# A change to a kernel

A Trainium2 kernel in Tile. Each change is traced through the code before it is run; then its result is given, and at the end why.

## The inputs

The reference program's inputs, by name, type and shape:

~~~text
L0_attn_x: float32 [16, 512, 128]
L0_attn_ln1_w: float32 [4, 128]
L0_attn_ln1_b: float32 [4, 128]
L0_attn_attn_w: float32 [4, 128, 384]
L0_attn_attn_b: float32 [4, 384]
L0_attn_aproj_w: float32 [4, 128, 128]
L0_attn_aproj_b: float32 [4, 128]
L0_attn_ln2_w: float32 [4, 128]
L0_attn_ln2_b: float32 [4, 128]
L0_attn_fc_w: float32 [4, 128, 512]
L0_attn_fc_b: float32 [4, 512]
L0_attn_mproj_w: float32 [4, 512, 128]
L0_attn_mproj_b: float32 [4, 128]
L0_ffn_router_w: float32 [8, 128]
L0_ffn_w_gate: float32 [8, 128, 256]
L0_ffn_w_up: float32 [8, 128, 256]
L0_ffn_w_down: float32 [8, 256, 128]
L1_attn_W_qkv: float32 [128, 3072]
L1_attn_W_out: float32 [1024, 128]
L1_ffn_router_weight: float32 [32, 128]
L1_ffn_router_bias: float32 [32]
L1_ffn_gate_w: float32 [32, 64, 128]
L1_ffn_up_w: float32 [32, 64, 128]
L1_ffn_down_w: float32 [32, 128, 64]
L1_ffn_shared_gate_w: float32 [128, 128]
L1_ffn_shared_up_w: float32 [128, 128]
L1_ffn_shared_down_w: float32 [128, 128]
~~~

## The kernel

This version passes the check below.

~~~python
import math
from contextlib import ExitStack
import numpy as np
import concourse.bass as bass
import concourse.tile as tile
from concourse import mybir
from concourse._compat import with_exitstack
F32 = mybir.dt.float32
BF16 = mybir.dt.bfloat16
AF = mybir.ActivationFunctionType
ALU = mybir.AluOpType
AX = mybir.AxisListType
P = 128
NB = 16
S = 512
NBLK = S // P
L = 4
NE0, HID0, K0 = 8, 256, 2
NE1, K1, NG, KG = 32, 4, 4, 2
NCH = 8
DH = 64
EPS = 1e-5
BIG = 1e30
MAGIC = 12582912.0
TWO_PI_BELOW = 6.283185
STEPS_M, STEPS_0, STEPS_1 = 41, 13, 21
LAG = 5
C_DHT, C_CEN, C_ID, C_TURN, C_TURN0, C_DESC, C_MEAN, C_MEAN0, C_G = 0, 128, 256, 384, 512, 640, 672, 673, 674
C_END = C_G + S
V_AB, V_FB, V_LN1W, V_LN1B, V_PB, V_LN2W, V_LN2B, V_MB, V_END = 0, 3, 7, 8, 9, 10, 11, 12, 13
W_QKV, W_PROJ, W_FC, W_MP, W_END = 0, 3, 4, 8, 12
B_Q, B_K, B_O, B_END = 0, 1, 2, 3
SWAP = [(i + 16) % 32 for i in range(32)]
@with_exitstack
def recurrent_kernel(ctx: ExitStack, tc: tile.TileContext, a, out):
    nc = tc.nc
    const = ctx.enter_context(tc.tile_pool(name="const", bufs=1))
    dram = ctx.enter_context(tc.tile_pool(name="dram", bufs=1, space=bass.MemoryType.DRAM))
    wl = ctx.enter_context(tc.tile_pool(name="wl", bufs=L))
    wf = ctx.enter_context(tc.tile_pool(name="wf", bufs=1))
    small = ctx.enter_context(tc.tile_pool(name="small", bufs=4))
    cst = const.tile([P, C_END], F32, name="cst")
    nc.sync.dma_start(cst, a["cst"])
    rw0 = const.tile([P, NE0], F32, name="rw0")
    nc.sync.dma_start(rw0, a["rw0"])
    vec = const.tile([P, L, V_END], F32, name="vec")
    nc.sync.dma_start(vec, a["vec"])
    lw = []
    for l in range(L):
        t = wl.tile([P, W_END, P], F32, tag="lw", name=f"lw{l}")
        nc.sync.dma_start(t, a["lw"][l])
        lw.append(t)
    rw1 = const.tile([P, NE1], F32, name="rw1")
    nc.sync.dma_start(rw1, a["rw1"])
    rb1 = const.tile([P, NE1], F32, name="rb1")
    nc.sync.dma_start(rb1, a["rb1"])
    msk = const.tile([P, 2 * P], F32, name="msk")
    nc.sync.dma_start(msk, a["msk"])
    idb = const.tile([P, P], BF16, name="idb")
    nc.sync.dma_start(idb, a["idb"])
    sel0 = const.tile([3 * NE0, NE0 * P], BF16, name="sel0")
    nc.sync.dma_start(sel0, a["sel0"])
    sel1 = const.tile([3 * NE1, NE1 * DH], BF16, name="sel1")
    nc.sync.dma_start(sel1, a["sel"])
    dht = cst[:, C_DHT : C_DHT + P]
    centre = cst[:, C_CEN : C_CEN + P]
    ident = cst[:, C_ID : C_ID + P]
    mean_col = cst[:, C_MEAN : C_MEAN + 1]
    basis = cst[:, C_TURN : C_TURN + P]
    basis0 = cst[:, C_TURN0 : C_TURN0 + P]
    mean_col0 = cst[:, C_MEAN0 : C_MEAN0 + 1]
    filt = cst[:, C_G : C_G + S]
    def desc(n):
        return cst[:, C_DESC + 32 - n : C_DESC + 32]
    nhalf = const.tile([P, NBLK], F32, name="nhalf")
    nc.gpsimd.memset(nhalf, -0.5)
    x1, xn1, g1 = (
        [dram.tile([P, S], F32, name=f"{n}_{b}", tag=f"{n}_{b}") for b in range(NB)] for n in ("x1", "xn1", "g1")
    )
    bias = const.tile([P, L, 10], F32, name="bias")
    turned = const.tile([P, L, 2], F32, name="turned")
    def fold(l, pa, pc, pool):
        w, v = lw[l], vec[:, l, :]
        pb = pa(f"pb{l}")
        for j in range(3):
            nc.tensor.matmul(
                pb[:, j : j + 1], lhsT=w[:, W_QKV + j, :], rhs=v[:, V_LN1B : V_LN1B + 1], start=True, stop=True
            )
        for j in range(4):
            nc.tensor.matmul(
                pb[:, 3 + j : 4 + j], lhsT=w[:, W_FC + j, :], rhs=v[:, V_LN2B : V_LN2B + 1], start=True, stop=True
            )
        for j, c in enumerate((V_PB, V_MB)):
            nc.tensor.matmul(pb[:, 8 + j : 9 + j], lhsT=basis, rhs=v[:, c : c + 1], start=True, stop=True)
        nc.vector.tensor_add(bias[:, l, :7], pb[:, :7], v[:, V_AB : V_AB + 7])
        nc.vector.tensor_copy(turned[:, l, :], pb[:, 8:10])
        nc.vector.tensor_scalar(bias[:, l, 7:], bias[:, l, :3], 1.0 / (2.0 * math.pi), 0.25, ALU.mult, ALU.add)
        for first, n, c in ((W_QKV, 3, V_LN1W), (W_FC, 4, V_LN2W)):
            blk = w[:, first : first + n, :]
            nc.vector.tensor_scalar_mul(blk, blk, v[:, c : c + 1])
            pw = pc(f"pw{l}{n}")
            nc.tensor.matmul(pw[:, : n * P], lhsT=basis0, rhs=blk.rearrange("p j m -> p (j m)"), start=True, stop=True)
            nc.vector.tensor_copy(blk.rearrange("p j m -> p (j m)"), pw[:, : n * P])
        tr = pool.tile([P, 5, P], F32, tag="wt", name=f"wt{l}")
        trf = tr.rearrange("p j m -> p (j m)")
        pt = pa(f"pt{l}")
        nc.tensor.matmul(pt[:, :P], lhsT=w[:, W_PROJ, :], rhs=dht, start=True, stop=True)
        nc.scalar.copy(trf[:, :P], pt[:, :P])
        pt = pc(f"pm{l}")
        for j in range(4):
            nc.tensor.transpose(pt[:, j * P : (j + 1) * P], w[:, W_MP + j, :], ident)
        nc.scalar.copy(trf[:, P:], pt)
        for j0, n, first in ((0, 1, W_PROJ), (1, 4, W_MP)):
            pt = pa(f"pu{l}{n}")
            for j in range(n):
                nc.tensor.matmul(pt[:, j * P : (j + 1) * P], lhsT=tr[:, j0 + j, :], rhs=basis, start=True, stop=True)
            nc.vector.tensor_copy(w[:, first : first + n, :].rearrange("p j m -> p (j m)"), pt[:, : n * P])
    def norm(src, dst, sq, bank, name, xs=None):
        if xs is not None:
            xc = bank(f"xc_{name}")
            nc.tensor.matmul(xc, lhsT=centre, rhs=src, start=True, stop=True)
            nc.scalar.activation(sq, xc, AF.Square)
            nc.scalar.copy(xs, xc)
        else:
            nc.scalar.activation(sq, src, AF.Square)
        pv = bank(f"pv_{name}")
        for k in range(NBLK):
            nc.tensor.matmul(
                pv[:, k : k + 1],
                lhsT=sq[:, k * P : (k + 1) * P],
                rhs=mean_col if xs is not None else mean_col0,
                start=True,
                stop=True,
            )
        yield
        ve = small.tile([P, NBLK], F32, tag="ve", name=f"ve_{name}")
        nc.vector.tensor_scalar_add(ve, pv[:, :NBLK], EPS)
        rs = small.tile([P, NBLK], F32, tag="rs", name=f"rs_{name}")
        nc.gpsimd.tensor_tensor(rs, in0=ve, in1=nhalf, op=ALU.pow)
        bc = bank(f"bc_{name}")
        for k in range(NBLK):
            nc.tensor.matmul(
                bc[:, k * P : (k + 1) * P],
                lhsT=rs[:, k : k + 1].to_broadcast([P, P]),
                rhs=ident,
                start=True,
                stop=True,
            )
        nc.vector.tensor_mul(dst, bc, src if xs is None else xs)
        yield
    def first_max(dst, work, ng, n, name):
        m = small.tile([P, ng], F32, tag="tkm", name=f"m_{name}")
        nc.vector.tensor_reduce(m, work, axis=AX.X, op=ALU.max)
        c = small.tile([P, ng, n], F32, tag="tkc", name=f"c_{name}")
        nc.vector.tensor_tensor(c, work, m.unsqueeze(2).to_broadcast([P, ng, n]), op=ALU.is_equal)
        nc.vector.tensor_tensor(c, c, desc(n).unsqueeze(1).to_broadcast([P, ng, n]), op=ALU.mult)
        cm = small.tile([P, ng], F32, tag="tkn", name=f"cm_{name}")
        nc.vector.tensor_reduce(cm, c, axis=AX.X, op=ALU.max)
        nc.vector.tensor_tensor(dst, c, cm.unsqueeze(2).to_broadcast([P, ng, n]), op=ALU.is_equal)
        return m
    def drop(work, oh):
        nc.vector.scalar_tensor_tensor(work, in0=oh, scalar=-3.0e38, in1=work, op0=ALU.mult, op1=ALU.add)
    def top_k(mask, work, ng, n, k, name):
        first_max(mask, work, ng, n, f"{name}0")
        last = mask
        for i in range(1, k):
            drop(work, last)
            last = small.tile([P, ng, n], F32, tag="tko", name=f"oh_{name}{i}")
            first_max(last, work, ng, n, f"{name}{i}")
            nc.vector.tensor_add(mask, mask, last)
    def to_rows(gates, n, pool, bank, tag, name):
        parts = small.tile([P, NBLK, 3, n], BF16, tag=f"gp{n}", name=f"gp_{name}", bufs=2)
        nc.vector.tensor_copy(parts[:, :, 0, :], gates)
        nc.vector.tensor_sub(gates, gates, parts[:, :, 0, :])
        nc.vector.tensor_copy(parts[:, :, 1, :], gates)
        nc.vector.tensor_sub(parts[:, :, 2, :], gates, parts[:, :, 1, :])
        gt = pool.tile([3 * n, S], BF16, tag=tag, name=f"gt_{name}", bufs=2)
        pg = bank(f"pt_{name}", BF16)
        for k in range(NBLK):
            nc.tensor.transpose(
                pg[: 3 * n, k * P : (k + 1) * P], parts[:, k, :, :].rearrange("p c e -> p (c e)"), idb
            )
        nc.scalar.copy(gt, pg[: 3 * n, :])
        return gt
    def ffn0(b, pool, ps, given):
        name = f"e{b}"
        x = pool.tile([P, S], F32, tag="x", name=f"x_{name}", bufs=2)
        nc.sync.dma_start(x, a["xT"][:, b * S : (b + 1) * S])
        xn = pool.tile([P, S], F32, tag="xn", name=f"xn_{name}", bufs=2)
        sq = pool.tile([P, S], F32, tag="h", name=f"sq_{name}", bufs=3)
        xs = pool.tile([P, S], F32, tag="h", name=f"xs_{name}", bufs=3)
        yield from norm(x, xn, sq, ps["b"], name, xs)
        pz = ps["b"](f"pz_{name}")
        nc.tensor.matmul(pz, lhsT=basis, rhs=xn, start=True, stop=True)
        z = pool.tile([P, S], F32, tag="z", name=f"z_{name}", bufs=4)
        nc.scalar.copy(z, pz)
        given[b] = [z, None]
        pl = ps["b"](f"pl_{name}")
        for k in range(NBLK):
            nc.tensor.matmul(
                pl[:, k * NE0 : (k + 1) * NE0], lhsT=xn[:, k * P : (k + 1) * P], rhs=rw0, start=True, stop=True
            )
        plv = pl[:, : NBLK * NE0].rearrange("p (k e) -> p k e", e=NE0)
        work = small.tile([P, NBLK, NE0], F32, tag="wk0", name=f"wk_{name}", bufs=1)
        nc.vector.tensor_copy(work, plv)
        sg = small.tile([P, NBLK, NE0], F32, tag="sg0", name=f"sg_{name}", bufs=1)
        nc.scalar.activation(sg, work, AF.Sigmoid)
        mask = small.tile([P, NBLK, NE0], F32, tag="mk0", name=f"mk_{name}", bufs=1)
        top_k(mask, work, NBLK, NE0, K0, f"{name}tk")
        yield
        nc.vector.tensor_mul(sg, sg, mask)
        den = small.tile([P, NBLK], F32, tag="den", name=f"den_{name}")
        nc.vector.tensor_reduce(den, sg, axis=AX.X, op=ALU.add)
        nc.vector.tensor_scalar_add(den, den, 1e-10)
        nc.vector.reciprocal(den, den)
        nc.vector.tensor_tensor(sg, sg, den.unsqueeze(2).to_broadcast([P, NBLK, NE0]), op=ALU.mult)
        gt = to_rows(sg, NE0, pool, ps["b"], "gt0", name)
        yield
        acc = ps["acc"](f"acc_{name}")
        for e in range(NE0):
            w = wf.tile([P, 6, P], F32, tag="ew0", name=f"w_{name}{e}", bufs=3)
            nc.sync.dma_start(w, a["ew0"][e])
            gb = ps["b"](f"gb_{name}{e}")
            nc.tensor.matmul(gb, lhsT=sel0[:, e * P : (e + 1) * P], rhs=gt, start=True, stop=True)
            xg = pool.tile([P, S], F32, tag="xg", name=f"xg_{name}{e}", bufs=2)
            nc.vector.tensor_mul(xg, gb, xn)
            for c in range(HID0 // P):
                pg = ps["g"](f"pg_{name}{e}{c}")
                nc.tensor.matmul(pg, lhsT=w[:, c, :], rhs=xn, start=True, stop=True)
                pu = ps["u"](f"pu_{name}{e}{c}")
                nc.tensor.matmul(pu, lhsT=w[:, 2 + c, :], rhs=xg, start=True, stop=True)
                h = pool.tile([P, S], F32, tag="h", name=f"h_{name}{e}{c}", bufs=3)
                nc.scalar.activation(h, pg, AF.Silu)
                nc.vector.tensor_mul(h, pu, h)
                nc.tensor.matmul(
                    acc,
                    lhsT=w[:, 4 + c, :],
                    rhs=h,
                    start=(e == 0 and c == 0),
                    stop=(e == NE0 - 1 and c == HID0 // P - 1),
                )
            yield
        g0 = pool.tile([P, S], F32, tag="g0", name=f"g0_{name}", bufs=3)
        nc.scalar.activation(g0, acc, AF.Silu)
        given[b][1] = g0
        yield
    def route1(xn, pool, bank, name):
        pl = bank(f"pl_{name}")
        for k in range(NBLK):
            nc.tensor.matmul(
                pl[:, k * NE1 : (k + 1) * NE1], lhsT=xn[:, k * P : (k + 1) * P], rhs=rw1, start=True, stop=True
            )
        shape = [P, NBLK, NE1]
        sc = small.tile(shape, F32, tag="sc1", name=f"sc_{name}", bufs=1)
        nc.scalar.activation(sc, pl[:, : NBLK * NE1].rearrange("p (k e) -> p k e", e=NE1), AF.Sigmoid)
        sfc = small.tile(shape, F32, tag="sf1", name=f"sfc_{name}", bufs=1)
        nc.vector.tensor_tensor(sfc, sc, rb1.unsqueeze(1).to_broadcast(shape), op=ALU.add)
        gv = sfc.rearrange("p k (g i) -> p (k g) i", g=NG)
        n8 = NE1 // NG
        oh = small.tile([P, NBLK * NG, n8], F32, tag="oh1", name=f"oh_{name}", bufs=1)
        m1 = first_max(oh, gv, NBLK * NG, n8, f"{name}ga")
        rest = small.tile([P, NBLK * NG, n8], F32, tag="re1", name=f"re_{name}", bufs=1)
        nc.vector.scalar_tensor_tensor(rest, in0=oh, scalar=-3.0e38, in1=gv, op0=ALU.mult, op1=ALU.add)
        gs = small.tile([P, NBLK, NG], F32, tag="gs1", name=f"gs_{name}", bufs=1)
        gsf = gs.rearrange("p k g -> p (k g)")
        nc.vector.tensor_reduce(gsf, rest, axis=AX.X, op=ALU.max)
        nc.vector.tensor_add(gsf, gsf, m1)
        yield
        gm = small.tile([P, NBLK, NG], F32, tag="gm1", name=f"gm_{name}", bufs=1)
        top_k(gm, gs, NBLK, NG, KG, f"{name}gb")
        nc.vector.tensor_tensor(
            gv, gv, gm.rearrange("p k g -> p (k g)").unsqueeze(2).to_broadcast([P, NBLK * NG, n8]), op=ALU.mult
        )
        mask = small.tile(shape, F32, tag="mk1", name=f"mk_{name}", bufs=1)
        top_k(mask, sfc, NBLK, NE1, K1, f"{name}ge")
        nc.vector.tensor_mul(sc, sc, mask)
        den = small.tile([P, NBLK], F32, tag="den", name=f"den_{name}")
        nc.vector.tensor_reduce(den, sc, axis=AX.X, op=ALU.add)
        nc.vector.tensor_scalar_add(den, den, 1e-20)
        nc.vector.reciprocal(den, den)
        nc.vector.tensor_scalar_mul(den, den, 2.5)
        nc.vector.tensor_tensor(sc, sc, den.unsqueeze(2).to_broadcast(shape), op=ALU.mult)
        gt = to_rows(sc, NE1, pool, bank, "gt1", name)
        yield
        return gt
    def ffn1(b, pool, ps):
        name = f"m{b}"
        x = pool.tile([P, S], F32, tag="x", name=f"x_{name}", bufs=2)
        nc.sync.dma_start(x, x1[b])
        xn = pool.tile([P, S], F32, tag="xm", name=f"xn_{name}", bufs=2)
        sq = pool.tile([P, S], F32, tag="h", name=f"sq_{name}", bufs=3)
        xs = pool.tile([P, S], F32, tag="h", name=f"xs_{name}", bufs=3)
        yield from norm(x, xn, sq, ps["b"], name, xs)
        nc.sync.dma_start(xn1[b], xn)
        gt = yield from route1(xn, pool, ps["b"], name)
        acc = ps["acc"](f"acc_{name}")
        for c in range(NE1 // 2 + 1):
            shared = c == NE1 // 2
            w = wf.tile([P, 3, P], F32, tag="ew1", name=f"w_{name}{c}", bufs=4)
            nc.sync.dma_start(w, a["ew1"][c])
            pg = ps["g"](f"pg_{name}{c}")
            nc.tensor.matmul(pg, lhsT=w[:, 0, :], rhs=xn, start=True, stop=True)
            pu = ps["u"](f"pu_{name}{c}")
            nc.tensor.matmul(pu, lhsT=w[:, 1, :], rhs=xn, start=True, stop=True)
            h = pool.tile([P, S], F32, tag="h", name=f"h_{name}{c}", bufs=3)
            nc.scalar.activation(h, pg, AF.Silu)
            nc.vector.tensor_mul(h, pu, h)
            if not shared:
                gb = ps["b"](f"gb_{name}{c}")
                nc.tensor.matmul(gb, lhsT=sel1[:, c * P : (c + 1) * P], rhs=gt, start=True, stop=True)
                nc.vector.tensor_mul(h, gb, h)
            nc.tensor.matmul(acc, lhsT=w[:, 2, :], rhs=h, start=(c == 0), stop=shared)
            yield
        g = pool.tile([P, S], F32, tag="x", name=f"g_{name}", bufs=2)
        nc.scalar.activation(g, acc, AF.Silu)
        nc.sync.dma_start(g1[b], g)
        yield
    def mixer_layer(l, s, big, A, bank, pool, name):
        w = lw[l]
        qkv = big.rearrange("p (i c) t -> p i c t", c=4)
        sq, h, z = big[:, 1, :], big[:, 9, :], big[:, 0, :]
        yield from norm(s, h, sq, bank, f"{name}a")
        raw, turns = qkv[:, :, 0, :], qkv[:, :, 3, :]
        for i in range(3):
            pq = bank(f"pq_{name}{i}")
            nc.tensor.matmul(pq, lhsT=w[:, W_QKV + i, :], rhs=h, start=True, stop=True)
            nc.scalar.activation(qkv[:, i, 0, :], pq, AF.Identity, bias=bias[:, l, i : i + 1])
            nc.sync.dma_start(qkv[8:, i, 2, :], qkv[: P - 8, i, 0, :])
            nc.sync.dma_start(qkv[:8, i, 2, :], qkv[P - 8 :, i, 0, :])
            nc.scalar.activation(
                qkv[:, i, 3, :], pq, AF.Identity, bias=bias[:, l, 7 + i : 8 + i], scale=1.0 / (2.0 * math.pi)
            )
            nc.gpsimd.memset(qkv[:, i, 1, 0:1], 0.0)
            d = (qkv[:, i, 0, 1:S], qkv[:, i, 0, 0 : S - 1])
            nc.gpsimd.tensor_sub(qkv[:, i, 1, 1:S], *(d if i == 2 else d[::-1]))
        yield
        n = A[:, 0:3, :]
        nc.vector.tensor_scalar_add(n, turns, MAGIC)
        nc.vector.scalar_tensor_tensor(turns, in0=n, scalar=-MAGIC, in1=turns, op0=ALU.add, op1=ALU.subtract)
        for i in range(3):
            nc.scalar.activation(
                qkv[:, i, 3, :], qkv[:, i, 3, :], AF.Sin, scale=TWO_PI_BELOW if i == 1 else -TWO_PI_BELOW
            )
        yield
        q, k, vv = (qkv[:, i, :, :] for i in range(3))
        g = pool.tile([P, S], F32, tag="g", name=f"g_{name}", bufs=2)
        nc.gpsimd.tensor_mul(A[:, 3, :], q[:, 0, :], k[:, 3, :])
        for i, op in ((1, "add"), (2, "sub"), (3, "sub")):
            nc.gpsimd.tensor_mul(g, q[:, i, :], k[:, 3 - i, :])
            getattr(nc.gpsimd, f"tensor_{op}")(A[:, 3, :], A[:, 3, :], g)
        def pairs(m):
            pr = pool.tile([P, 4, S], F32, tag="pr", name=f"pr_{name}{m}", bufs=2)
            if m == 0:
                nc.vector.tensor_mul(pr, q, k)
                nc.vector.tensor_sub(pr[:, 0:2, :], pr[:, 0:2, :], pr[:, 2:4, :])
            else:
                if m == 1:
                    parts = ((slice(0, 4, 2), slice(1, 4, 2)), (slice(1, 4, 2), slice(0, 4, 2)))
                else:
                    parts = ((slice(0, 2), slice(2, 4)), (slice(2, 4), slice(0, 2)))
                for j, (i0, i1) in enumerate(parts):
                    nc.vector.tensor_mul(pr[:, 2 * j : 2 * j + 2, :], q[:, i0, :], k[:, i1, :])
                nc.vector.tensor_add(pr[:, 0:2, :], pr[:, 0:2, :], pr[:, 2:4, :])
            return pr[:, 0, :], pr[:, 1, :]
        p0, p1 = pairs(0)
        nc.vector.tensor_sub(A[:, 0, :], p0, p1)
        p0, p1 = pairs(1)
        nc.vector.tensor_add(A[:, 1, :], p0, p1)
        p0, p1 = pairs(2)
        nc.vector.tensor_sub(A[:, 2, :], p1, p0)
        nc.vector.tensor_mul(A, A, vv)
        nc.vector.tensor_add(A[:, 0:2, :], A[:, 0:2, :], A[:, 2:4, :])
        yield
        py = bank(f"py_{name}")
        for i in range(2):
            nc.tensor.matmul(py, lhsT=dht, rhs=A[:, i, :], start=(i == 0), stop=(i == 1))
        nc.vector.tensor_mul(z, py, filt)
        po = bank(f"po_{name}")
        nc.tensor.matmul(po, lhsT=w[:, W_PROJ, :], rhs=z, start=True, stop=True)
        s1 = pool.tile([P, S], F32, tag="s", name=f"s1_{name}", bufs=5)
        nc.vector.scalar_tensor_tensor(
            s1, in0=po, scalar=turned[:, l, 0:1], in1=s, op0=ALU.add, op1=ALU.add
        )
        yield
        yield from norm(s1, h, sq, bank, f"{name}b")
        hid = A
        for j in range(4):
            pf = bank(f"pf_{name}{j}")
            nc.tensor.matmul(pf, lhsT=w[:, W_FC + j, :], rhs=h, start=True, stop=True)
            nc.scalar.activation(hid[:, j, :], pf, AF.Gelu, bias=bias[:, l, 3 + j : 4 + j])
        yield
        pm = bank(f"pm_{name}")
        for j in range(4):
            nc.tensor.matmul(pm, lhsT=w[:, W_MP + j, :], rhs=hid[:, j, :], start=(j == 0), stop=(j == 3))
        s2 = pool.tile([P, S], F32, tag="s", name=f"s2_{name}", bufs=5)
        nc.vector.scalar_tensor_tensor(
            s2, in0=pm, scalar=turned[:, l, 1:2], in1=s1, op0=ALU.add, op1=ALU.add
        )
        yield
        return s2
    def mixer_stream(seqs, pool, bank, p, given):
        for b in seqs:
            name = f"f{b}"
            while b not in given:
                yield
            s = given[b][0]
            for l in range(L):
                big = pool.tile([P, 12, S], F32, tag=f"big{p}", name=f"big_{name}l{l}")
                A = pool.tile([P, 4, S], F32, tag=f"A{p}", name=f"A_{name}l{l}")
                s = yield from mixer_layer(l, s, big, A, bank, pool, f"{name}l{l}")
            while given[b][1] is None:
                yield
            x = pool.tile([P, S], F32, tag="xe", name=f"x_{name}", bufs=2)
            nc.sync.dma_start(x, a["xT"][:, b * S : (b + 1) * S])
            g0 = given[b][1]
            pn = bank(f"pn_{name}")
            nc.tensor.matmul(pn, lhsT=basis, rhs=s, start=True, stop=True)
            nc.vector.tensor_mul(g0, pn, g0)
            nc.gpsimd.tensor_add(x, x, g0)
            nc.sync.dma_start(x1[b], x)
            yield
    with (
        tc.tile_pool(name="first", bufs=1) as pool,
        tc.tile_pool(name="psum1", bufs=1, space=bass.MemoryType.PSUM) as psum,
    ):
        def banks(tag, n=1):
            return lambda name, dtype=F32: psum.tile([P, S], dtype, tag=tag, name=name, bufs=n)
        mb = [banks(f"m{p}") for p in range(2)]
        for l in range(L):
            fold(l, mb[0], mb[1], pool)
        ps = {t: banks(t, n) for t, n in (("b", 1), ("g", 2), ("u", 2), ("acc", 1))}
        given = {}
        def steps(gens):
            for g in gens:
                yield from g
        mixers = [mixer_stream(range(p, NB, 2), pool, mb[p], p, given) for p in range(2)]
        for _ in steps(ffn0(b, pool, ps, given) for b in range(2)):
            pass
        def experts():
            for b in range(2, NB + 2):
                if b < NB:
                    yield from ffn0(b, pool, ps, given)
                if b >= 4:
                    yield from ffn1(b - 4, pool, ps)
        feed, due = experts(), 0.0
        for turn in range(STEPS_M * NB // 2 + LAG):
            pair = turn // STEPS_M
            rate = ((STEPS_0 if pair < 7 else 0) + (STEPS_1 if pair else 0)) / STEPS_M
            for p in range(2):
                if 0 <= turn - p * LAG < STEPS_M * NB // 2:
                    next(mixers[p])
                due += rate
                while due >= 1.0:
                    next(feed, None)
                    due -= 1.0
        for _ in feed:
            pass
        for _ in steps(ffn1(b, pool, ps) for b in range(NB - 2, NB)):
            pass
    aw = []
    for i in range(2):
        t = wl.tile([P, NCH // 2, B_END, P], F32, tag="lw", name=f"aw{i}")
        nc.sync.dma_start(t, a["aw"][i])
        aw.append(t)
    wv = wl.tile([P, NCH * P], F32, tag="lw", name="wv")
    nc.sync.dma_start(wv, a["wv"])
    def rope(w, xn, tabs, dst, pool, ps, name):
        pa = ps["pa"](f"pa_{name}")
        nc.tensor.matmul(pa, lhsT=w, rhs=xn, start=True, stop=True)
        t = pool.tile([P, S], F32, tag="t", name=f"t_{name}", bufs=3)
        nc.vector.stream_shuffle(t, pa, SWAP)
        nc.vector.tensor_mul(dst, pa, tabs[0])
        nc.gpsimd.tensor_mul(t, t, tabs[1])
        nc.gpsimd.tensor_add(dst, dst, t)
    def values(xn, h, pool, ps, name):
        v = pool.tile([P, NBLK, S], F32, tag="v", name=f"v_{name}{h}", bufs=2)
        for i in range(NBLK):
            pv = ps["pa"](f"pv_{name}{i}{h}")
            nc.tensor.matmul(
                pv, lhsT=xn[:, i * P : (i + 1) * P], rhs=wv[:, h * S : (h + 1) * S], start=True, stop=True
            )
            nc.scalar.copy(v[:, i, :], pv)
        return v
    def attention(b, rtab, pool, ps, name):
        xn = pool.tile([P, S], F32, tag="xn", name=f"xn_{name}", bufs=3)
        nc.sync.dma_start(xn, xn1[b])
        g = pool.tile([P, S], F32, tag="g", name=f"g_{name}", bufs=3)
        nc.sync.dma_start(g, g1[b])
        x = pool.tile([P, S], F32, tag="x", name=f"x_{name}", bufs=3)
        nc.sync.dma_start(x, x1[b])
        acc = ps["acc"](f"acc_{name}")
        for c in range(NCH):
            if c % 4 == 0:
                v = values(xn, c // 4, pool, ps, name)
            w = aw[c // 4][:, c % 4, :, :]
            cn = f"{name}c{c}"
            q = pool.tile([P, S], F32, tag="q", name=f"q_{cn}", bufs=2)
            rope(w[:, B_Q, :], xn, (rtab[:, 0, :], rtab[:, 1, :]), q, pool, ps, f"{cn}q")
            k = pool.tile([P, S], F32, tag="k", name=f"k_{cn}", bufs=2)
            rope(w[:, B_K, :], xn, (rtab[:, 2, :], rtab[:, 3, :]), k, pool, ps, f"{cn}k")
            po = ps["po"](f"po_{cn}")
            for j in range(NBLK // 2):
                jn = f"{cn}j{j}"
                scs = [ps["ps"](f"sc_{jn}h{hd}") for hd in range(2)]
                pe = pool.tile([P, 2, 2, 256], F32, tag="pe", name=f"pe_{jn}", bufs=3)
                nm = small.tile([P, 2, 2], F32, tag="nm", name=f"nm_{jn}")
                sm = small.tile([P, 2, 2], F32, tag="sm", name=f"sm_{jn}")
                for i in range(2):
                    wd = 2 * j + i
                    lo = 0 if wd else P
                    for hd in range(2):
                        r = slice(hd * DH, (hd + 1) * DH)
                        nc.tensor.matmul(
                            scs[hd][:, i * 256 + lo : (i + 1) * 256],
                            lhsT=q[r, wd * P : (wd + 1) * P],
                            rhs=k[r, (wd - 1) * P + lo : (wd + 1) * P],
                            start=True,
                            stop=True,
                        )
                for hd in range(2):
                    for i in range(2):
                        lo = 0 if 2 * j + i else P
                        nc.vector.tensor_tensor_reduce(
                            pe[:, hd, i, lo:],
                            scs[hd][:, i * 256 + lo : (i + 1) * 256],
                            msk[:, lo:],
                            1.0,
                            3.0e38,
                            ALU.add,
                            ALU.min,
                            nm[:, hd, i : i + 1],
                        )
                        nc.scalar.activation(
                            pe[:, hd, i, lo:],
                            pe[:, hd, i, lo:],
                            AF.Exp,
                            bias=nm[:, hd, i : i + 1],
                            scale=-1.0,
                            accum_out=sm[:, hd, i : i + 1],
                        )
                nc.vector.reciprocal(sm, sm)
                for hd in range(2):
                    for i in range(2):
                        lo = 0 if 2 * j + i else P
                        nc.gpsimd.tensor_scalar(
                            pe[:, hd, i, lo:], pe[:, hd, i, lo:], sm[:, hd, i : i + 1], 1.0, ALU.mult, ALU.mult
                        )
                first = 1 if j == 0 else 0
                ptss = []
                for hd in range(2):
                    pt = ps["pt"](f"pt_{jn}h{hd}")
                    for t in range(first, 4):
                        nc.tensor.transpose(
                            pt[:, t * P : (t + 1) * P], pe[:, hd, t // 2, (t % 2) * P : (t % 2 + 1) * P], ident
                        )
                    pts = pool.tile([P, 4, P], F32, tag="pts", name=f"pts_{jn}h{hd}", bufs=4)
                    dst = pts.rearrange("p t k -> p (t k)")[:, first * P :]
                    if hd:
                        nc.vector.tensor_copy(dst, pt[:, first * P :])
                    else:
                        nc.scalar.copy(dst, pt[:, first * P :])
                    ptss.append(pts)
                for i in range(2):
                    wd = 2 * j + i
                    for t in range(0 if wd else 1, 2):
                        for hd in range(2):
                            nc.tensor.matmul(
                                po[hd * DH : (hd + 1) * DH, wd * P : (wd + 1) * P],
                                lhsT=v[:, wd - 1 + t, c % 4 * P + hd * DH : c % 4 * P + (hd + 1) * DH],
                                rhs=ptss[hd][:, 2 * i + t, :],
                                start=(t == 0 or wd == 0),
                                stop=(t == 1),
                            )
            oc = pool.tile([P, S], F32, tag="oc", name=f"oc_{cn}", bufs=2)
            nc.scalar.copy(oc, po)
            nc.tensor.matmul(acc, lhsT=w[:, B_O, :], rhs=oc, start=(c == 0), stop=(c == NCH - 1))
        nc.vector.tensor_mul(g, acc, g)
        nc.gpsimd.tensor_add(g, g, x)
        nc.sync.dma_start(out[:, b * S : (b + 1) * S], g)
    with (
        tc.tile_pool(name="second", bufs=1) as pool,
        tc.tile_pool(name="psum2", bufs=1, space=bass.MemoryType.PSUM) as psum,
    ):
        ps = {
            tag: (lambda name, tag=tag, n=n: psum.tile([P, S], F32, tag=tag, name=name, bufs=n))
            for tag, n in (("pa", 2), ("ps", 2), ("pt", 2), ("po", 1), ("acc", 1))
        }
        rtab = pool.tile([P, 4, S], F32, name="rtab")
        nc.scalar.dma_start(rtab, a["rope"])
        for b in range(NB):
            attention(b, rtab, pool, ps, f"a{b}")
def _constants():
    import ml_dtypes
    h, d = np.arange(P) // 8, np.arange(P) % 8
    ang = 2.0 * np.pi * (np.outer(h, h) / 16.0 + np.outer(d, d) / 8.0)
    dht = np.cos(ang) + np.sin(ang)
    ks, kh, kd = np.fft.fftfreq(S), np.fft.fftfreq(16)[h], np.fft.fftfreq(8)[d]
    km = np.sqrt(ks[None, :] ** 2 + kh[:, None] ** 2 + kd[:, None] ** 2 + 1e-10)
    real = np.cos(np.arctan(np.log(km + 1e-10)))
    lam, t = np.arange(S) / S, np.arange(S) * 0.1
    mod = np.sin(t + lam) * np.cos(t - 2.0 * lam + 0.5 * lam**2)
    filt = real * (1.0 + 0.1 * mod)[None, :] / P
    cst = np.zeros((P, C_END), np.float64)
    cst[:, C_DHT : C_DHT + P] = dht
    cst[:, C_CEN : C_CEN + P] = np.eye(P) - 1.0 / P
    cst[:, C_ID : C_ID + P] = np.eye(P)
    cst[:, C_DESC : C_DESC + 32] = np.arange(32, 0, -1)
    r = np.full(P, -1.0 / np.sqrt(P))
    r[0] += 1.0
    turn = np.eye(P) - 2.0 * np.outer(r, r) / (r @ r)
    cst[:, C_TURN : C_TURN + P] = turn
    cst[:, C_TURN0 + 1 : C_TURN0 + P] = turn[:, 1:]
    cst[:, C_MEAN] = 1.0 / P
    cst[1:, C_MEAN0] = 1.0 / P
    cst[:, C_G : C_G + S] = filt
    r = np.arange(DH) % 32
    dims = np.arange(DH) // 32 * 16 + r + np.where(r < 16, 0, 16)
    inv = 1.0 / 10000.0 ** (np.arange(0, DH, 2) / DH)
    dd = np.tile(dims, 2)
    fr = inv[dd % 32][:, None] * np.arange(S)[None, :]
    sign = np.where(dd < 32, -1.0, 1.0)[:, None]
    cos, sin = np.cos(fr), np.sin(fr) * sign
    rope = np.stack([-cos / 8.0, -sin / 8.0, cos, sin], axis=1)
    i, j = np.arange(P)[:, None], np.arange(P)[None, :]
    msk = np.hstack([np.where(j >= i, 0.0, BIG), np.where(j <= i, 0.0, BIG)])
    expert = np.arange(NE1 * DH)[None, :] // DH
    sel = np.arange(3 * NE1)[:, None] % NE1 == expert
    sel0 = np.arange(3 * NE0)[:, None] % NE0 == np.arange(NE0 * P)[None, :] // P
    return {
        "cst": cst.astype(np.float32),
        "rope": rope.astype(np.float32),
        "msk": msk.astype(np.float32),
        "idb": np.eye(P).astype(ml_dtypes.bfloat16),
        "sel": sel.astype(ml_dtypes.bfloat16),
        "sel0": sel0.astype(ml_dtypes.bfloat16),
    }
def _layout(i):
    def cols(v, n):
        return v.reshape(L, n, P).transpose(0, 2, 1)
    aw = i["L0_attn_attn_w"].reshape(L, P, 16, 3, 8).transpose(0, 1, 3, 2, 4)
    ab = i["L0_attn_attn_b"].reshape(L, 16, 3, 8).transpose(0, 2, 1, 3)
    lw = np.concatenate(
        [
            aw.reshape(L, P, 3, P),
            i["L0_attn_aproj_w"].reshape(L, P, 1, P),
            i["L0_attn_fc_w"].reshape(L, P, 4, P),
            i["L0_attn_mproj_w"].reshape(L, 4, P, P).transpose(0, 2, 1, 3),
        ],
        axis=2,
    )
    vec = np.concatenate(
        [cols(ab.reshape(L, 3 * P), 3), cols(i["L0_attn_fc_b"], 4)]
        + [
            cols(i[f"L0_attn_{n}"], 1)
            for n in ("ln1_w", "ln1_b", "aproj_b", "ln2_w", "ln2_b", "mproj_b")
        ],
        axis=2,
    ).transpose(1, 0, 2)
    wqkv = i["L1_attn_W_qkv"].reshape(P, 3, NCH, 2, 2, 2, 16)
    q, k = (wqkv[:, n].transpose(0, 1, 2, 4, 3, 5) for n in range(2))
    wo = i["L1_attn_W_out"].reshape(NCH, P, P).transpose(1, 0, 2)
    pack = np.stack([p.reshape(P, NCH, P) for p in (q, k)] + [wo], axis=2)
    pack = pack.reshape(P, 2, NCH // 2, B_END, P).transpose(1, 0, 2, 3, 4)
    gate0, up0 = (i[f"L0_ffn_w_{n}"].reshape(NE0, P, 2, P) for n in ("gate", "up"))
    down0 = i["L0_ffn_w_down"].reshape(NE0, 2, P, P).transpose(0, 2, 1, 3)
    gate1, up1 = (i[f"L1_ffn_{n}_w"].reshape(NE1 // 2, P, P).transpose(0, 2, 1) for n in ("gate", "up"))
    down1 = i["L1_ffn_down_w"].transpose(0, 2, 1).reshape(NE1 // 2, P, P)
    experts = np.stack([gate1, up1, down1], axis=2).reshape(NE1 // 2, P, 3 * P)
    shared = np.concatenate([i[f"L1_ffn_shared_{n}_w"].T for n in ("gate", "up", "down")], axis=1)[None]
    return {
        "xT": i["L0_attn_x"].reshape(NB * S, P).T,
        "lw": lw,
        "vec": vec,
        "aw": pack,
        "wv": i["L1_attn_W_qkv"][:, 2 * NCH * P :],
        "rw0": i["L0_ffn_router_w"].T,
        "ew0": np.stack([gate0, up0, down0], axis=2).reshape(NE0, P, 6 * P),
        "rw1": i["L1_ffn_router_weight"].T,
        "rb1": np.broadcast_to(i["L1_ffn_router_bias"], (P, NE1)),
        "ew1": np.concatenate([experts, shared]),
    }
def kernel(**inputs):
    import concourse.bacc as bacc
    from concourse.bass_utils import run_bass_kernel_spmd as run
    arrays = {k: np.ascontiguousarray(v) for k, v in _layout({k: np.asarray(v) for k, v in inputs.items()}).items()}
    arrays.update({k: np.ascontiguousarray(v) for k, v in _constants().items()})
    nc = bacc.Bacc("TRN2", target_bir_lowering=False, num_devices=1)
    aps = {
        k: nc.dram_tensor(f"in_{k}", v.shape, mybir.dt.from_np(v.dtype), kind="ExternalInput").ap()
        for k, v in arrays.items()
    }
    out = nc.dram_tensor("out_T", (P, NB * S), F32, kind="ExternalOutput").ap()
    with tile.TileContext(nc, schedule_with_timeline_sim=True) as tc:
        recurrent_kernel(tc, aps, out)
    r = run(nc, [{f"in_{k}": v for k, v in arrays.items()}], core_ids=[0])
    return np.ascontiguousarray(r.results[0]["out_T"].T).reshape(NB, S, P)
~~~

## The check

Each version is built for the chip and then run in the instruction-level simulator with its race detector on. The run must end, and the outputs must be finite and agree with the reference within bounds. A version can fail by a data race, a semaphore race, a deadlock, NaN or inf, wrong values, a read of memory that it has not written, or a refusal by the build. The simulator fills memory that was never written with NaN and refuses most reads of bytes that still belong to an earlier tile. Tile gives a tile its slot at its first write; tiles of one tag take their slots in the order in which the code first writes them, while other ready work may be reordered; a deadlock over slots is found when the kernel is built. The race detector takes semaphore waits and drains, with what follows from them, as order. Queue order serves between TensorE's matmuls and transposes, except in the row-tile case below; on another engine it does not order a compute instruction's write after an earlier compute instruction's read, whatever the distance. It also counts as data races, when nothing orders them, two engines on one PSUM bank and 32-partition quadrant, reads included; two matmuls from different row tiles of one tiling mode into one bank and quadrant; and two Pool instructions in which different Q7 cores both read or both write the same 16 partitions, the cores being counted from each operand's start partition. A wait on an engine's compute instruction covers its earlier compute instructions. Most reads of SBUF or PSUM bytes last written under another tensor's name are refused, padding included.

## Change 1, to the kernel above

~~~diff
--- before.py
+++ after.py
@@ -425,10 +425,11 @@
     ):
         def banks(tag, n=1):
             return lambda name, dtype=F32: psum.tile([P, S], dtype, tag=tag, name=name, bufs=n)
-        mb = [banks(f"m{p}") for p in range(2)]
+        mb = [banks("w", 7)] * 2
         for l in range(L):
             fold(l, mb[0], mb[1], pool)
-        ps = {t: banks(t, n) for t, n in (("b", 1), ("g", 2), ("u", 2), ("acc", 1))}
+        ps = {t: banks("w", 7) for t in ("b", "g", "u")}
+        ps["acc"] = banks("acc", 1)
         given = {}
         def steps(gens):
             for g in gens:
~~~

### Trace

1. The diff, line by line.
- `mb = [banks("w", 7)] * 2`: both mixer streams, and `fold`'s `pa`/`pc`, leave PSUM tags m0 and m1 (one bank each) for one tag "w" with seven slots.
- `ps = {t: banks("w", 7) for t in ("b", "g", "u")}`: b (1), g (2) and u (2) join the same tag.
- `ps["acc"] = banks("acc", 1)`: the accumulator keeps its tag and its single bank.

2. Space. Before: m0 1 + m1 1 + b 1 + g 2 + u 2 + acc 1 = 8. After: 7 + 1 = 8 banks. Each tile is at most [128, 512] F32 = 2048 B per partition, one bank; the Trainium skill's PSUM page gives 8 banks. `psum2` opens after the `with` closes. It fits.

3. Python binding. `banks` is a function, so each lambda closes over its own `tag` and `n`; every call passes `bufs=7` for "w". `[f] * 2` repeats a stateless function, and each call makes a new tile. Tile prefixes (pb, pw, pt, pm, pu, xc_, pv_, bc_, pz_, pl_, gb_, pg_, pu_, pq_, py_, po_, pf_, pm_, pn_) stay distinct among the merged tags: `pm{l}` against `pm_{name}`, `pt{l}` against `pt_{name}`. Closed.

4. Do the tiles held across a `yield` exhaust seven slots? In `norm`, `pv` is written, then `yield`, then `tensor_scalar_add(ve, pv[:, :NBLK], EPS)`. `xc` has its last read, `nc.scalar.copy(xs, xc)`, before that yield, and `bc` is read before the second. In `route1`, `pl` is read by the Sigmoid before its yield; in `ffn0`, `pl` by `tensor_copy(work, plv)`; `to_rows` copies `pg` out at once. So each stream carries at most one `pv` over a yield, and there are three streams: two mixers and the feed.

5. First trips. `fold(0)`: `pb` is read by three Vector instructions before `pw` is written; `pw`, `pt`, `pm`, `pu` follow one at a time. Live 1. The first two `ffn0` run alone: at most `xc`/`pv`, then `gb` or `pg` + `pu`, so 2.

6. Middle trip. Both mixers may hold a `pv`; the feed runs an expert: `gb` is read by `tensor_mul(xg, gb, xn)` before `pg`; then `pg` and `pu` are live. Total 4. In `ffn1`, `gb` comes after `pg` and `pu` are read. A mixer step with four `pf` or three `pq` reads each before the next is written in the code. A generous bound is 3 held + 3 local = 6, below 7. Last trip: the closing `ffn1` calls run alone, 2 live.

7. Can the shared order deadlock? One tag now orders first writes across three streams. Between mixer 0's `pv` and its read come up to a mixer 1 step (2 tiles) and feed steps (up to 5 tiles each), more than seven later tiles. If slots were taken in strict rotation, the eighth would wait for `pv`, whose reader is later in the code. However, the scheduler allocates from a pool of free slots at first write, so the others cycle through the remaining slots.

8. Test that with the earliest unissued instruction in code order. All its data producers are issued; the "w" slots taken belong only to tiles first written earlier in code; by step 6 fewer than seven are unreleased. It can take one. The same holds for "acc": `ffn0`'s Silu of `acc` precedes `ffn1`'s first write, both in one feed. The SBUF tags and their code order are unchanged. No cycle.

9. Does bank sharing mix accumulation groups? `py` (`start=(i == 0)`) and `pm` (`start=(j == 0)`) each own a whole bank while open, and `acc` has its own tag. The skill's PSUM page says a first matmul clears the bank's bits on its quadrants; other tiles sit in other banks. The multi-column tiles (`pv`, `bc`, `pl`, `pb`) start every matmul and never accumulate; clearing bits keeps data.

10. BF16 in a shared slot: `pg[: 3 * n, ...]` is written over all 512 columns and read on the same rows. A later F32 tile begins with `start=True`, so leftover bits or words do not matter. Every read is of written columns: `pb[:, :7]` and `[8:10]`, `pl[:, : NBLK * NE1]`, `pv[:, :NBLK]`.

11. Races. A bank passing from, say, `pg` (ScalarE reader) to a mixer's `pq` waits on the release, which depends on all accessors. Row tiles: among the matmuls into `psum1`, `gb` with K = 24 or 96 and all other operands start at partition 0, so no two of these matmuls have different row positions. GpSimd still touches only SBUF.

12. Weighing: no fault found. The riskiest new access is the `pv` tile held over a yield among seven shared slots; the free-slot allocation and the live count of at most 6 close it. Forecast: the version passes, the residual risk being a slot deadlock at build.

Verdict before the run: it passes the check (chance of passing: 87 in 100).

### Result

The version deadlocked.

~~~text
DeadlockException: Deadlock detected!
Tile aw0_17419 (needed by I-17420, InstDMACopy from kernel.py::464) is waiting for a slot of tag 'lw' of pool 'wl' (bufs=4); all of that tag's slots are held by lw0_75, lw1_77, lw2_79, lw3_81.
Tile x_f4_6409 (needed by I-6410, InstDMACopy from kernel.py::414) is waiting for a slot of tag 'xe' of pool 'first' (bufs=2); all of that tag's slots are held by x_f2_4297, x_f3_4555.
Tile w_m14_4046 (needed by I-4047, InstDMACopy from kernel.py::300) is waiting for a slot of tag 'ew1' of pool 'wf' (bufs=4); all of that tag's slots are held by w_m10_3919, w_m11_3966, w_m12_3984, w_m13_4009.
Tile g0_e5_3723 (needed by I-3724, InstActivation from kernel.py::244) is waiting for a slot of tag 'g0' of pool 'first' (bufs=3); all of that tag's slots are held by g0_e2_1494, g0_e3_2211, g0_e4_2644.
Tile w_e63_4628 (needed by I-4629, InstDMACopy from kernel.py::222) is waiting for a slot of tag 'ew0' of pool 'wf' (bufs=3); all of that tag's slots are held by w_e60_4533, w_e61_4562, w_e62_4592.
Tile big_f4l0_4325 (needed by I-4413, InstMemset from kernel.py::333) is waiting for a slot of tag 'big0' of pool 'first' (bufs=1); all of that tag's slots are held by big_f2l3_3770.
Tile acc_m1_3918 (needed by I-3931, InstMatmult from kernel.py::312) is waiting for a slot of tag 'acc' of pool 'psum1' (bufs=1); all of that tag's slots are held by acc_e5_3456.
Tile h_m13_4015 (needed by I-4016, InstActivation from kernel.py::306) is waiting for a slot of tag 'h' of pool 'first' (bufs=3); all of that tag's slots are held by h_m10_3925, h_m11_3972, h_m12_3990.
If the tiles on a line above must be live at the same time, raise bufs= for their tag or give some of them another tag.
  line 694, in kernel: with tile.TileContext(nc, schedule_with_timeline_sim=True) as tc:
~~~

## Trying a fix

g0_e5 waits for g0_e2, g0_e3 or g0_e4. The feed counts put ffn0(5)'s last step at 74, but mixer 0 reads g0_e2 in f2's end block at turn 81, after about 92 feed steps. Thus acc_m1 waits behind acc_e5. The h tiles of m1's chunks 0 to 2 stay held, h_m13 and w_m14 stall, and chunk 4's `pg` has no weights. `mb = [banks("w", 7)] * 2` queues f2's later banks behind that `pg` in first-write order, so f2 never frees g0_e2; separate m0/m1 tags let it run ahead. More banks cannot help a blocked first write. In code order e2 to e5 are live together, so `g0` needs four slots; adding one keeps the sharing. The other lines are downstream.

~~~diff
--- before.py
+++ after.py
@@ -241,5 +241,5 @@
                 )
             yield
-        g0 = pool.tile([P, S], F32, tag="g0", name=f"g0_{name}", bufs=3)
+        g0 = pool.tile([P, S], F32, tag="g0", name=f"g0_{name}", bufs=4)
         nc.scalar.activation(g0, acc, AF.Silu)
         given[b][1] = g0
~~~

Four slots hold e2 to e5. e6 comes at feed step 109, after f3's end near step 101; later pairs repeat this with at most four live. In code order z needs three of its four slots, s three of five, and "w" stays below seven, so the earliest unissued instruction can proceed. SBUF grows by 2048 B, from about 206976 to 209024 B per partition, under 208 KiB. The risks are that tight space and a miscounted tag. Chance of passing: 88 in 100.

The patched version passed the check.

The run confirms that a fourth `g0` slot ends the deadlock and that the space suffices; the exact byte total and the counts for `z`, `s` and `w` were not measured. The patched version was not run on a chip. The patch cures the fault for the check and keeps the seven shared banks. It gives up 2048 B per partition of SBUF, while the mixers remain tied to the feed by first-write order.

## Why change 1 failed

The deciding rule is the check's: tiles of one tag are first written in the order of the code. A free bank does not let a later `w` tile pass an earlier one whose inputs are missing.

Before the change this order never tied a mixer's bank to a feed bank. With tags `m0` and `m1` a mixer could pass a stalled feed and reach its last read of `g0`, `nc.gpsimd.tensor_add(x, x, g0)`. Three `g0` slots were therefore enough, although the code order needs four.

On a chip. The build stops while the instructions are being ordered, so no program exists and nothing reaches a chip.

The trace in hindsight. Step 8 went wrong: "All its data producers are issued; the "w" slots taken belong only to tiles first written earlier in code … No cycle." It checked only "w" and "acc", and relied on the other tags being "unchanged". Its line on "acc" missed that the Silu of `acc` itself needs a `g0` slot, which later mixer code frees. Step 7 named the shared order, then reduced it to a count of free slots; order binds even with slots free. Step 12 rests its "close it" on the same count, so it is false too.

Step 6's "6, below 7" counts in code order. While the fault holds back a reader such as the Silu into `h_m13`, its `pg` and `pu` stay held, and Tile may write ready tiles early, such as `gb` of c=3, whose matmul needs no `h`. The patched version keeps seven banks and passes, so the number of banks was not the fault.

Step 5 has a slip without effect on the result: two Vector instructions read `pb`, not three, since the third reads `bias`.

To carry over. When streams that used separate tags are merged into one tag, count live tiles of every other tag in code order; where a slot is freed only by later code of another stream, give that tag enough slots for the code order or check that this stream can still run ahead under the merged first-write order, since extra slots of the merged tag do not relax it.
